# A change to a kernel

A Trainium2 kernel in raw Bass. Each change is traced through the code before it is run; then its result is given, and at the end why.

## The inputs

From the reference program:

~~~python
kernel_name = 'mk_sandwich_d2_jaxref_r8_67a172'
~~~

The reference program's inputs, by name, type and shape:

~~~text
L0_attn_x: float32 [16, 256, 128]
L0_attn_wq: float32 [128, 128]
L0_attn_wkv: float32 [256, 128]
L0_attn_wo: float32 [128, 128]
L0_attn_gamma: float32 [128]
L0_attn_beta: float32 [128]
L0_ffn_in_proj_w: float32 [384, 128]
L0_ffn_in_proj_b: float32 [384]
L0_ffn_out_w: float32 [128, 128]
L0_ffn_out_b: float32 [128]
L0_ffn_ln1_g: float32 [128]
L0_ffn_ln1_b: float32 [128]
L0_ffn_router_w: float32 [8, 128]
L0_ffn_router_b: float32 [8]
L0_ffn_w1: float32 [8, 128, 128]
L0_ffn_b1: float32 [8, 128]
L0_ffn_w2: float32 [8, 128, 128]
L0_ffn_b2: float32 [8, 128]
L0_ffn_ln2_g: float32 [128]
L0_ffn_ln2_b: float32 [128]
L1_attn_ln_g: float32 [128]
L1_attn_ln_b: float32 [128]
L1_attn_W_in: float32 [128, 256]
L1_attn_conv_w: float32 [128, 1, 4]
L1_attn_conv_b: float32 [128]
L1_attn_dt_w: float32 [128, 128]
L1_attn_dt_b: float32 [128]
L1_attn_B_w: float32 [128, 16]
L1_attn_C_w: float32 [128, 16]
L1_attn_log_A: float32 [128]
L1_attn_D_param: float32 [128]
L1_attn_W_out: float32 [128, 128]
L1_ffn_w1_w: float32 [512, 128]
L1_ffn_w1_s: float32 [512]
L1_ffn_w2_w: float32 [512, 128]
L1_ffn_w2_s: float32 [512]
L1_ffn_h1_w: float32 [512, 512]
L1_ffn_h1_s: float32 [512]
L1_ffn_h2_w: float32 [512, 512]
L1_ffn_h2_s: float32 [512]
L1_ffn_w3_w: float32 [128, 512]
L1_ffn_w3_s: float32 [128]
~~~

## The kernel

This version passes the check below. Parts that the changes do not touch are left out, as marked.

~~~python
from contextlib import ExitStack
import concourse.bass as bass
from concourse import mybir
F32 = mybir.dt.float32
BF16 = mybir.dt.bfloat16
F32R = mybir.dt.float32r
U32 = mybir.dt.uint32
ALU = mybir.AluOpType
ACT = mybir.ActivationFunctionType
AX = mybir.AxisListType
P = 128
D = 128
NB, NT = 16, 256
# ... lines 14 to 23 left out
HID = 4
# ... lines 25 to 30 left out
for _name, _n in (("bq", 1), ("bk", 1), ("bv", 1), ("b1", NE), ("ln_g", 1), ("ln_b", 1), ("conv_w", 4), ("conv_b", 1),
                  ("dt_b", 1), ("log_A", 1), ("D_param", 1), ("w1_s", HID), ("w2_s", HID), ("h1_s", HID), ("h2_s", HID)):
# ... lines 33 to 66 left out
class LayerNorm:
# ... lines 68 to 76 left out
    def stats(self, dve, chain, src, l):
        for b in range(self.k):
            last = dve.bn_stats(self.st[l][:, b, :], src(b))
        chain.link(last)
        for b in range(self.k):
            last = dve.bn_aggr(self.mv[l][:, b, :], self.st[l][:, b, :])
        last.then_inc(self.mv_ready, 1)
# ... lines 84 to 105 left out
def build(nc, a, out):
    with ExitStack() as ctx:
# ... lines 108 to 111 left out
        ps = ctx.enter_context(nc.psum_tensor("ps", [P, 8, 512], F32))
# ... lines 113 to 133 left out
        w_m1 = sb("w_m1", [P, HID * D])
        w_m2 = sb("w_m2", [P, HID * D])
        w_h1 = sb("w_h1", [P, HID, HID * D])
        w_h2 = sb("w_h2", [P, HID, HID * D])
# ... lines 138 to 141 left out
        hid = sb("hid", [P, HID, 4 * P])
        ctx.close()
        ctx = outer
        h0_h, h0_l = (sb(n, [P, HID, 4 * P], F32R) for n in ("h0_h", "h0_l"))
        w_m3 = sb("w_m3", [P, HID, D])
        w3_s = sb("w3_s", [P, HID, D])
# ... lines 148 to 215 left out
        a_ln1, a_ln2, a_ln3, b_ln0, b_ln1, b_ln2, b_ln3 = (
            LayerNorm(n, 2, sb, lambda m: outer.enter_context(nc.semaphore(m)))
# ... lines 218 to 220 left out
        wm_h, wm_l = (sb(n, [P, 2, HID * D], F32R) for n in ("wm_h", "wm_l"))
        wh_h, wh_l = (sb(n, [P, 2, HID, HID * D], F32R) for n in ("wh_h", "wh_l"))
        new = lambda m: outer.enter_context(nc.semaphore(m))
        c_ve, c_rs = ([sb(f"{n}{k}", [P, 2, 2]) for k in range(4)] for n in ("c_ve", "c_rs"))
        c_ln1, c_ln2 = (LayerNorm(n, 2, sb, new, 4) for n in ("c_ln1", "c_ln2"))
# ... lines 226 to 243 left out
        c_r = [sb(f"c_r{k}", [P, 2, D]) for k in range(4)]
        h1_h, h1_l = (sb(n, [P, HID, 4 * P], F32R) for n in ("h1_h", "h1_l"))
# ... lines 246 to 254 left out
        hid_behind = sb("hid_behind", [P, HID, 4 * P])
        ctx.close()
        ctx = outer
        last_weights = [(wm_h[:, 0, :], wm_l[:, 0, :], w_m1[:, :]), (wm_h[:, 1, :], wm_l[:, 1, :], w_m2[:, :])]
        for w, whole in ((0, w_h1), (1, w_h2)):
            last_weights += [(wh_h[:, w, m, :], wh_l[:, w, m, :], whole[:, m, :]) for m in range(HID)]
        loads = {
            "a": [(ident[:, :], "c_ident"), (headmask[:, :], "c_headmask"), (vmask[:, :], "c_vmask"),
                  (pp[:, :], "pp"), (wa[:, :, :], "wa")],
            "b": [(rows[:, :, :], "rows"), (stage_f[2][:, :], "c_same"), (stage_f[3][:, :, :], "c_negsel"), (wf[:, :, :], "wf"), (w_router[:, :], "w_router"), (w_e1[:, :, :], "w_e1"), (w_e2[:, :, :], "w_e2"),
                  (b_e2[:, :], "b_e2"), (router_b[:, :, :], "router_b"), (iota[:, :], "c_iota")],
            "c": [(w_in[:, :], "w_in"), (w_dt[:, :], "w_dt"), (w_b[:, :], "w_b"), (w_c[:, :], "w_c"),
                  (w_conv[:, :, :], "conv_r"), (w_bR[:, :, :], "w_bR"), (w_cR[:, :, :], "w_cR"), (w_out[:, :], "w_out"),
                  (bmask[:, :, :, :], "c_bmask"), (cmask[:, :], "c_cmask"), (first[:, :], "c_first")],
            "d": [(w_m1[:, :], "w_m1"), (w_m2[:, :], "w_m2"), (w_h1[:, :, :], "w_h1"), (w_h2[:, :, :], "w_h2"),
                  (w_m3[:, :, :], "w_m3"), (w3_s[:, :, :], "w3_s")],
        }
        W_ALL = {k: 16 * len(v) for k, v in loads.items()}
        W_ALL["a"] += 16 * 2
        SEMS = """a_xn a_xb a_t_ps a_xh a_xl b_xh b_xl a_qk_ps a_v_ps a_qT a_hbd a_vbd a_s_ps a_tau a_m_ps a_msgT a_y_ps
            a_y a_zn a_z a_o a_x a_stored b_xn b_xb b_t_ps b_qk_ps b_v_ps b_kT b_hbd b_vT b_vbd b_s_ps b_sm b_ex
            b_pT b_m_ps b_ctx b_ctxt_ps b_msgT b_y b_y_ps b_zn b_h b_ht_ps b_hT b_hTl b_l_ps b_lg b_le b_hot b_hott_ps b_hotT b_on b_z b_o
            b_x c_xn_ c_t_ps c_xT_ c_in_ps c_zs_ c_xs_ c_dt_ps c_b_ps c_c_ps c_zb_ c_sp_
            c_dt_ c_dec c_bcT c_prod c_g1_ps c_term c_ys c_xd c_cbd c_wall c_wt_ps c_u c_yi1 c_bbd c_xr c_br_ps c_wendT c_st_ps
            c_hs c_hct_ps c_hcT c_yi_ps c_y c_out_ps c_o_ c_x d_xn_ d_t_ps d_xh d_xl d_y_ps d_yr d_o_ d_x d_stored""".split()
        S = {n: sem(n) for n in SEMS}
        he_ps, he_ready, e_done = (sem(n) for n in ("he_ps", "he_ready", "e_done"))
        IN, DT, BR, STATE, PAIRS, BC = 0, 1, 2, 3, 4, 5
        NDB = 2 * NB // 4
        LAST = NDB - 1
        b_sum_read, split_done = sem("b_sum_read"), sem("split_done")
        LATE, HE, ACC = 4, 5, 7
        def msg_ps(b):
            return ps[:, b, 0:2 * G * (BLK + 4)].rearrange("p (k g c) -> p k g c", k=2, c=BLK + 4)
        m_gu_ps, m_gate, m_raw, m_high, m_h0, m_h1_ps, m_h1_high, m_h1, m_h2_ps, m_h2, m_split, m_low = (
            sem(n) for n in ("m_gu_ps", "m_gate", "m_raw", "m_high", "m_h0", "m_h1_ps", "m_h1_high", "m_h1", "m_h2_ps",
                             "m_h2", "m_split", "m_low"))
        def up_bank(b, m):
            if (b, m) in TAIL_UP:
                return TAIL_UP[b, m]
            return 6
        def hidden_bank(b, w, m):
# ... lines 297 to 308 stand in the diff
            return HE if n < -1 else 0
        def nth(b, m):
            return HID * b + m + 1
        x1 = nc.dram_tensor("x1", (NB, NT, D), F32, kind="Internal").ap()
        by_seq = lambda t: t.rearrange("b (h p) d -> (b h) p d", p=P)
        by_step = lambda t: t.rearrange("b (k s) d -> k s b d", s=8)
        def xblk(t, i, c):
            return t[:, bass.ds(i + c, 1), :].rearrange("p o d -> p (o d)")
        def heads(g):
            return slice(BLK * g, BLK * g + BLK)
        def pair_bank(t):
            return BR if t == 0 else BC
        def bank(l, b, lo=0, hi=512):
            return ps[:, 4 * l + b, lo:hi]
        block = ctx.enter_context(nc.Block())
        @block.sync
        def _(sp):
            def load(per, first, issue):
                for l in LANES:
                    issue(0, l)
                with sp.Fori(1, ITER) as i:
                    for l in LANES:
                        sp.wait_ge(x_loaded[l], i * (16 * per) + first)
                        issue(i, l)
            def weights(part):
                for dst, name in loads[part]:
                    sp.dma_start(dst, a[name]).then_inc(w_loaded[part], 16)
            def load_step(src):
                def issue(i, l):
                    for b in range(2):
                        sp.dma_start(xblk(xB, i * 4, 2 * l + b),
                                     by_step(src)[bass.ds(i * 4 + 2 * l + b, 1)].rearrange("o s b d -> (o s) b d")
                                     ).then_inc(x_loaded[l], 16)
                return issue
            for t in range(NB):
                if t >= 2:
                    sp.wait_ge(x_loaded[t % 2], 16 * (t // 2))
                sp.dma_start(x[:, 2 * t:2 * t + 2, :], by_seq(a["x"])[2 * t:2 * t + 2].rearrange("b p d -> p b d")
# ... lines 347 to 362 left out
        def _(pool):
# ... lines 364 to 476 left out
            def stored(t):
                pool.wait_ge(S["c_o_"], t + 1)
                xt = xB[:, 2 * t:2 * t + 2, :]
                pool.tensor_tensor(xt, xt, c_r[t % 4][:, :, :], ALU.add).then_inc(S["c_x"], 1)
# ... lines 481 to 487 left out
                pool.tensor_tensor(xt, xt, d_y[:, :, :], ALU.add).then_inc(S["d_x"], 1)
            def step_c(n, have):
                chain.clear()
                entering, leaving = block_of(n, 4), block_of(n, 7)
                if n == 0:
                    products(1)
                if have(-2):
                    c_ln2.rstd_and_shift(pool, chain, eps, half, minus, (n - 2) % 4, n - 1)
                if entering is not None:
                    input_scale(entering)
# ... lines 498 to 514 left out
            def tail():
                chain.clear()
                output_scale(LAST - 2)
                c_ln2.rstd_and_shift(pool, chain, eps, half, minus, (NB - 1) % 4, NB)
                stored(NB - 1)
                input_scale(LAST)
                for b in (LAST - 2, LAST - 1, LAST):
                    if b > LAST - 2:
# ... lines 523 to 543 left out
        def _(act):
# ... lines 545 to 713 left out
            def output_norm(t):
                m = t % 4
                c_ln2.apply_act(act, lambda b: c_r[m][:, b, :], lambda b: c_r[m][:, b, :], m, t + 1
                                ).then_inc(S["c_o_"], 1)
            def states_out(t):
                act.wait_ge(S["c_hct_ps"], t + 1)
                act.activation(flat3(hcT[t % 2][:, :, :]), ps[:, STATE, :], ACT.Copy).then_inc(S["c_hcT"], 1)
# ... lines 721 to 735 left out
                if place == 1 and n == NB - 1:
                    decays(0)
            def weight_heads(n):
                if n == 0:
                    act.wait_ge(w_loaded["d"], W_ALL["d"])
                    act.wait_ge(S["b_x"], NB)
                for hi, lo, w in last_weights[2 * n:2 * n + 2]:
                    act.activation(hi, w, ACT.Copy).then_inc(m_split, 1)
            def turned_tokens(b):
                act.wait_ge(S["d_t_ps"], b + 1)
                if b == 0:
                    act.wait_ge(m_low, 2)
                act.activation(d_xh[:, :], ps[:, turned_bank(b), :], ACT.Copy).then_inc(S["d_xh"], 1)
            def gated(b, m):
                act.wait_ge(m_gu_ps, nth(b, m))
                act.activation(gate[m % 2][:, :], ps[:, up_bank(b, m), :], ACT.Silu, scale=vec("w1_s", m)).then_inc(m_gate, 1)
            def high0(b, m):
                if b == 0 and m == 0:
                    act.wait_ge(m_low, 2 + HID)
                act.wait_ge(m_raw, nth(b, m))
                act.activation(h0_h[:, m, :], raw[m % 2][:, :], ACT.Copy).then_inc(m_high, 1)
            def hidden1(b, m):
                act.wait_ge(m_h1_ps, nth(b, m))
                if m >= 2:
                    act.wait_ge(m_h1, nth(b, m - 2))
                chain.link(act.activation(raw[m % 2][:, :], ps[:, hidden_bank(b, 0, m), :], ACT.Gelu, scale=vec("h1_s", m)))
                act.activation(h1_h[:, m, :], raw[m % 2][:, :], ACT.Copy).then_inc(m_h1_high, 1)
            def hidden2(b, m):
                act.wait_ge(m_h2_ps, nth(b, m))
                dst = hid_behind if b >= LAST - 1 else hid
                act.activation(dst[:, m, :], ps[:, hidden_bank(b, 1, m), :], ACT.Gelu, scale=vec("h2_s", m)).then_inc(m_h2, 1)
            def step_c(n, have):
                chain.clear()
                entering, middle, ending = block_of(n, 4), block_of(n, 5), block_of(n, 6)
                if n == 0:
                    in_and_out(1)
                if have(1):
                    parts_of_step(n + 1)
                if have(2):
# ... lines 775 to 797 stand in the diff
                if entering is not None:
                    turned_tokens(entering)
# ... lines 800 to 820 stand in the diff
                    hidden1(middle, 3)
                if have(2):
                    in_and_out(n + 2)
                if n < 5:
                    weight_heads(n)
# ... lines 826 to 837 stand in the diff
                hidden1(b, 0)
                hidden1(b, 1)
                turned_tokens(c)
                hidden1(b, 2)
                hidden1(b, 3)
                gated(c, 0)
                gated(c, 1)
                high0(c, 0)
                high0(c, 1)
                for m in range(HID):
                    hidden2(b, m)
                gated(c, 2)
                gated(c, 3)
                high0(c, 2)
                high0(c, 3)
                for m in range(HID):
                    hidden1(c, m)
                for m in range(HID):
                    hidden2(c, m)
            for n in range(-6, NB + 1):
                step_b(n, n % 4, within(n))
                fill(n, 1)
            for n in range(0, NB + 1):
                step_c(n, within(n))
            tail()
        @block.vector
        def _(dve):
            chain = Chain(dve, dve_chain)
            dve.wait_ge(w_loaded["a"], W_ALL["a"])
            dve.tensor_copy(band[:, :], stage_f[1][:, :]).then_inc(cast_ready, 1)
            def split(dst_h, dst_l, src, done, before):
                dve.tensor_copy(dst_h, src).then_inc(done, 1)
                dve.wait_ge(done, before + 1)
                dve.tensor_tensor(dst_l, src, dst_h.bitcast(F32), ALU.subtract).then_inc(done, 1)
            def low_part(l, b, n, high, done):
                dve.wait_ge(high, n)
                dve.tensor_tensor(xl[l][:, :], ps[:, b, 0:NT], xh[l][:, :].bitcast(F32), ALU.subtract).then_inc(done, 1)
            def values(l, b, done):
# ... lines 876 to 886 left out
            def step_a(n, l, have):
                chain.clear()
                o = 1 - l
                if have(-1):
# ... lines 891 to 895 left out
                    a_ln2.stats(dve, chain, lambda b: t_y[o][:, b, :], o)
# ... lines 897 to 905 left out
                if have(3):
                    dve.wait_ge(x_loaded[o], 16 * ((n + 3) // 2 + 1))
                    a_ln1.stats(dve, chain, lambda b: x[:, 2 * n + 6 + b, :], o)
# ... lines 909 to 913 left out
                if have(-1):
                    dve.wait_ge(S["a_z"], n)
                    a_ln3.stats(dve, chain, lambda b: t_z[o][:, b, :], o)
# ... lines 917 to 929 left out
            def late_filling(n, q, have):
# ... lines 931 to 934 left out
                b_ln1.stats(dve, chain, lambda b: t_y[l][:, b, :], l)
# ... lines 936 to 973 left out
                b_ln0.stats(dve, chain, lambda b: xblk(xB, n * 2, 12 + b), l)
# ... lines 975 to 987 left out
            def step_b(n, q, have):
# ... lines 989 to 995 left out
                if have(2):
# ... lines 997 to 1000 left out
                    b_ln1.stats(dve, chain, lambda b: t_y[l][:, b, :], l)
# ... lines 1002 to 1040 left out
                if have(-1):
                    dve.wait_ge(S["b_z"], n)
                    b_ln3.stats(dve, chain, lambda b: t_z[o][:, b, :], o)
                if have(6):
# ... lines 1045 to 1048 left out
                    b_ln0.stats(dve, chain, lambda b: xblk(xB, n * 2, 12 + b), l)
# ... lines 1050 to 1082 left out
                if have(0):
                    b_ln2.stats(dve, chain, lambda b: t_yo[l][:, b, :], l)
# ... lines 1085 to 1111 left out
            def terms(t, k):
                l = t % 2
                if k == 0:
                    dve.wait_ge(S["c_wall"], t + 1)
                    if t + 1 < NB:
                        dve.wait_ge(S["c_bcT"], t + 2)
                dve.wait_ge(S["c_g1_ps"], 2 * t + k + 1)
                w = wall[l][:, :, :, :].rearrange("p c s t -> p s c t")
                split = lambda v: v.rearrange("p s (g c) t -> p s g c t", g=4)[:, :, 2 * k:2 * k + 2]
                dve.tensor_tensor(split(term[l][:, 0:HALF * PAIR].rearrange("p (s c t) -> p s c t", s=HALF, t=CH)),
                                  split(w[:, HALF:CH]),
                                  ps[:, PAIRS:PAIRS + 2, 0:WIDE].rearrange("p g (s c t) -> p s g c t", s=HALF, t=CH), ALU.mult)
                dve.tensor_tensor(split(term[l][:, HALF * PAIR:].rearrange("p (s c t) -> p s c t", s=HALF, t=HALF)),
                                  split(w[:, 0:HALF, :, HALF:CH]),
                                  ps[:, PAIRS:PAIRS + 2, WIDE:BC_AT].rearrange("p g (s c t) -> p s g c t", s=HALF, t=HALF),
                                  ALU.mult).then_inc(S["c_term"], 1)
            def add_sums(t):
                l = t % 2
                dve.wait_ge(S["c_ys"], t + 1)
                dve.wait_ge(S["c_yi1"], t + 1)
                chain.link(dve.tensor_tensor(yi[l][:, :], yi[l][:, :], term[l][:, (HALF - 1) * PAIR:HALF * PAIR], ALU.add))
            def gated(t):
                l = t % 2
                dve.wait_ge(S["c_zs_"], t + 1)
                by_chunk = lambda v: v.rearrange("p (k s t) -> p k s t", k=2, t=CH)
                dve.tensor_tensor(ya[l][:, :].rearrange("p (k t s) -> p k s t", k=2, t=CH), by_chunk(yi[l][:, :]),
                                  by_chunk(zs[t % 4][:, :]), ALU.mult).then_inc(S["c_y"], 1)
# ... lines 1139 to 1146 left out
            def summed_steps(t):
                l = t % 2
                dve.tensor_tensor_scan(cdt[l][:, :], first[:, :], dt[l][:, :], 0.0, ALU.mult, ALU.add
                                       ).then_inc(S["c_dt_"], 1)
            def statistics(t):
                dve.wait_ge(S["b_x"], t + 1)
                c_ln1.stats(dve, chain, lambda b: xblk(xB, 2 * t, b), t % 4)
            def weighted_input(t):
                l = t % 2
                dve.tensor_tensor(wall[l][:, :, CH - 1, :], dt[l][:, :].rearrange("p (c t) -> p c t", t=CH),
                                  xs[l][:, :].rearrange("p (c t) -> p c t", t=CH), ALU.mult).then_inc(S["c_u"], 1)
# ... lines 1158 to 1165 left out
            def states(t):
                l = t % 2
                dve.wait_ge(S["c_st_ps"], t + 1)
                state = ps[:, STATE, :].rearrange("p (n c) -> p n c", c=NCH)
                chain.link(dve.tensor_tensor(hc[l][:, :, NB:NCH], hd[:, :, :], state[:, :, 0:NB], ALU.add))
                chain.link(dve.tensor_tensor(hd[:, :, :], hc[l][:, :, NB:NCH], decay(t, 1), ALU.mult))
                dve.tensor_tensor(hc[1 - l][:, :, 0:NB], hd[:, :, :], state[:, :, NB:NCH], ALU.add).then_inc(S["c_hs"], 1)
            def residual(t):
                m = t % 4
                dve.wait_ge(S["c_out_ps"], t + 1)
                dve.wait_ge(S["c_xr"], t + 1)
                if t >= 4:
                    dve.wait_ge(S["c_x"], t - 3)
                chain.link(dve.tensor_tensor(c_r[m][:, :, :], blocks(ps[:, DT, 0:NT]), c_xn[m][:, :, :], ALU.add))
            def inputs_by_chunk(t):
                dve.wait_ge(S["c_br_ps"], t + 1)
                dve.tensor_tensor(flat3(bbd[t % 2][:, :, :]), ps[:, BR, :], bmask[:, :, :, :].rearrange("p k n c -> p (k n c)"),
                                  ALU.mult).then_inc(S["c_bbd"], 1)
            def fill(n):
                if n == NB - 1:
# ... lines 1186 to 1188 left out
                    summed_steps(0)
                    weighted_input(0)
                    inputs_by_chunk(0)
            def tokens_in(b):
                dve.wait_ge(S["c_x"], 2 * b + 2)
                d_ln1.stats(dve, chain, lambda i: xblk(xB, 4 * b, i), 0)
            def tokens_normed(b):
                d_ln1.apply(dve, lambda i: d_xn[:, i, :], lambda i: xblk(xB, 4 * b, i), 0, b + 1).then_inc(S["d_xn_"], 1)
            def tokens_low(b):
                dve.wait_ge(S["d_xh"], b + 1)
                dve.tensor_tensor(d_xl[:, :], ps[:, turned_bank(b), :], d_xh[:, :].bitcast(F32), ALU.subtract
                                  ).then_inc(S["d_xl"], 1)
            def raised(b, m):
                dve.wait_ge(m_gate, nth(b, m))
                if m >= 2:
                    dve.wait_ge(m_h0, nth(b, m - 2))
                elif b >= 1:
                    dve.wait_ge(m_h1, nth(b - 1, m + 2))
                dve.scalar_tensor_tensor(out=raw[m % 2][:, :], in0=ps[:, up_bank(b, m) + 1, :], scalar=vec("w2_s", m),
                                         in1=gate[m % 2][:, :], op0=ALU.mult, op1=ALU.mult).then_inc(m_raw, 1)
            def low0(b, m):
                if b == 0 and m == 0:
                    dve.wait_ge(m_low, 2 + 2 * HID)
                dve.wait_ge(m_high, nth(b, m))
                dve.tensor_tensor(h0_l[:, m, :], raw[m % 2][:, :], h0_h[:, m, :].bitcast(F32), ALU.subtract).then_inc(m_h0, 1)
            def low1(b, m):
                dve.wait_ge(m_h1_high, nth(b, m))
                dve.tensor_tensor(h1_l[:, m, :], raw[m % 2][:, :], h1_h[:, m, :].bitcast(F32), ALU.subtract).then_inc(m_h1, 1)
            def scaled(b):
                dve.wait_ge(S["d_y_ps"], b + 1)
                if b >= 1:
                    dve.wait_ge(S["d_x"], b)
                dve.tensor_tensor(flat3(d_y[:, :, :]), ps[:, last_bank(b), :], flat3(w3_s[:, :, :]), ALU.mult
                                  ).then_inc(S["d_yr"], 1)
            def tokens_out(b):
                dve.wait_ge(S["d_yr"], b + 1)
                d_ln2.stats(dve, chain, lambda i: d_y[:, i, :], 0)
            def output_normed(b):
                d_ln2.apply(dve, lambda i: d_y[:, i, :], lambda i: d_y[:, i, :], 0, b + 1).then_inc(S["d_o_"], 1)
            def step_c(n, have):
                chain.clear()
                entering, middle, ending, leaving = (block_of(n, k) for k in (4, 5, 6, 7))
                if entering is not None:
                    tokens_in(entering)
                if have(2):
# ... lines 1234 to 1239 stand in the diff
                if have(0):
                    decay_products(n)
# ... lines 1242 to 1307 stand in the diff
            def tail():
# ... lines 1309 to 1315 stand in the diff
                low0(b, 1)
                raised(b, 3)
                low0(b, 2)
                low0(b, 3)
                output_normed(b - 1)
                tokens_in(c)
                low1(b, 0)
                tokens_normed(c)
                low1(b, 1)
                tokens_low(c)
                low1(b, 2)
                low1(b, 3)
                raised(c, 0)
                raised(c, 1)
                low0(c, 0)
                low0(c, 1)
                raised(c, 2)
                raised(c, 3)
                low0(c, 2)
                low0(c, 3)
                scaled(b)
                tokens_out(b)
                for m in range(HID):
                    low1(c, m)
                output_normed(b)
                scaled(c)
                tokens_out(c)
                output_normed(c)
            for n in range(-6, NB + 1):
                if NB - 3 <= n < NB - 1:
                    conv_input(n - (NB - 3))
                step_b(n, n % 4, within(n))
                if NB - 5 <= n < NB - 1:
                    statistics(n - (NB - 5))
            for n in range(0, NB + 1):
                step_c(n, within(n))
            tail()
        @block.tensor
        def _(pe):
# ... lines 1355 to 1486 left out
            def step_b(n, q, have):
# ... lines 1488 to 1560 left out
                if have(3):
                    if have(1):
                        pe.wait_ge(S["b_hotT"], n + 2)
                    elif have(2):
# ... lines 1565 to 1585 left out
            def step_size(t):
                if t >= 3:
                    pe.wait_ge(c_ln2.mv_ready, t - 2)
                if t >= 1:
                    pe.wait_ge(S["c_cbd"], t)
                pe.matmul(ps[:, DT, 0:NT], w_dt[:, :], xs[t % 2][:, :], start=True, stop=True).then_inc(S["c_dt_ps"], 1)
            def turned_input(t):
                if t >= 1:
                    pe.wait_ge(S["c_zs_"], t)
                turn(IN, c_xq[t % 2], 2, S["c_xn_"], t + 1, S["c_t_ps"])
            def from_states(t):
                l = t % 2
                pe.wait_ge(S["c_hcT"], t + 1)
                pe.wait_ge(S["c_cbd"], t + 1)
                by_group = lambda v: v.rearrange("p (c g t) -> p g c t", g=4, t=CH)
                for g in range(4):
                    last = pe.matmul(by_group(ps[:, STATE, 0:NT])[:, g], hcT[l][:, g, :], by_group(cbd[l][:, :])[:, g],
                                     start=True, stop=True)
                last.then_inc(S["c_yi_ps"], 1)
            def outputs_by_chunk(t):
                pe.wait_ge(S["c_zb_"], t + 1)
                pe.matmul(ps[:, DT, NT:2 * NT], flat3(w_cR[:, :, :]), xs[t % 2][:, :], start=True, stop=True
                          ).then_inc(S["c_c_ps"], 1)
            def convolved(t):
                l = t % 2
                if t == 0:
                    pe.wait_ge(zero_ready, 2)
                pe.wait_ge(S["c_xT_"], t + 1)
                by_chunk = lambda v: v.rearrange("p (c t) -> p c t", t=CH)
                for k in range(4):
                    pe.matmul(by_chunk(ps[:, IN, 0:NT]), w_conv[:, k, :], c_xT[l][:, :, k:k + CH],
                              start=(k == 0), stop=(k == 3))
                pe.matmul(by_chunk(ps[:, IN, NT:2 * NT]), w_in[:, D:2 * D], c_xT[l][:, :, 3:3 + CH],
                          start=True, stop=True).then_inc(S["c_in_ps"], 1)
            def chunk_weights(t):
                pe.wait_ge(S["c_wall"], t + 1)
                if t >= 1:
                    pe.wait_ge(S["c_yi1"], t)
                for c in range(2):
                    last = pe.transpose(ps[:, STATE, P * c:P * c + P],
                                        wall[t % 2][:, 16 * c:16 * c + 16, :, CH - 1].rearrange("p c s -> p (c s)"), ident[:, :])
# ... lines 1627 to 1632 stand in the diff
                last.then_inc(S["c_br_ps"], 1)
            def chunk_states(t):
                l = t % 2
                pe.wait_ge(S["c_bbd"], t + 1)
                pe.wait_ge(S["c_wendT"], t + 1)
                for c in range(2):
                    dst = ps[:, STATE, :].rearrange("p (n c) -> p n c", c=NCH)[:, :, 16 * c:16 * c + 16]
                    last = pe.matmul(dst, wendT[l][:, c, :], bbd[l][:, c, :].rearrange("p (n c) -> p n c", c=16),
                                     start=True, stop=True)
                last.then_inc(S["c_st_ps"], 1)
            def projected(t):
                pe.wait_ge(S["c_y"], t + 1)
                if t + 2 < NB:
                    pe.wait_ge(S["c_cbd"], t + 3)
                out_tokens(DT, ya[t % 2], w_out[:, :], S["c_out_ps"])
            def pairs(t, k):
                l = t % 2
                if k == 0:
                    pe.wait_ge(S["c_prod"], t + 1)
                if t == 0 and k == 0:
                    pe.wait_ge(b_sum_read, NB)
                else:
                    pe.wait_ge(S["c_term"], 2 * t + k)
                for g in range(2):
                    part = heads(2 * k + g)
                    last = pe.matmul(ps[:, PAIRS + g, 0:BC_AT], ones[part, :], prod[l][part, :], start=True, stop=True)
                last.then_inc(S["c_g1_ps"], 1)
            def turned_states(t):
                pe.wait_ge(S["c_hs"], t + 1)
                for g in range(4):
                    last = pe.transpose(ps[:, STATE, P * g:P * g + P],
                                        flat3(hc[t % 2][:, :, :]).rearrange("p (m g) -> p g m", g=4)[:, g, :], ident[:, :])
                last.then_inc(S["c_hct_ps"], 1)
            def fill(n, place):
                if place == 0 and n == NB - 3:
                    turned_input(0)
                if place == 1 and n == NB - 3:
                    convolved(0)
                if place == 0 and n == NB - 2:
                    in_and_out(0)
                    step_size(0)
                    turned_input(1)
                if place == 1 and n == NB - 2:
                    outputs_by_chunk(0)
                    convolved(1)
                    inputs_by_chunk(0)
            def gate_and_up(b, m):
                if m == 0:
# ... lines 1681 to 1689 stand in the diff
                cols = slice(P * m, P * m + P)
                for w in range(2):
                    last = product(ps[:, up_bank(b, m) + w, :], wm_h[:, w, cols], wm_l[:, w, cols], d_xh[:, :], d_xl[:, :], True)
                last.then_inc(m_gu_ps, 1)
            def hidden(b, w, m):
                src_h, src_l, ready, done = ((h0_h, h0_l, m_h0, m_h1_ps), (h1_h, h1_l, m_h1, m_h2_ps))[w]
                if m == 0:
                    if b == 0:
                        pe.wait_ge(m_low, 2 + HID * (w + 1))
                    pe.wait_ge(ready, nth(b, HID - 1))
                elif m >= 2 and b < LAST - 1:
                    pe.wait_ge((m_h1_high, m_h2)[w], nth(b, m - 2))
                for k in range(HID):
                    last = product(ps[:, hidden_bank(b, w, m), :], wh_h[:, w, k, P * m:P * m + P],
                                   wh_l[:, w, k, P * m:P * m + P], src_h[:, k, :], src_l[:, k, :], k == 0)
# ... lines 1705 to 1710 stand in the diff
                        last = pe.matmul(ps[:, last_bank(b), P * c:P * c + P], src[:, k, P * c:P * c + P], w_m3[:, k, :],
                                         start=(k == 0), stop=(k == HID - 1))
                last.then_inc(S["d_y_ps"], 1)
            def tokens_turned(b):
                if 1 <= b < LAST:
                    pe.wait_ge(m_h2, nth(b - 1, HID - 2))
                turn(turned_bank(b), d_xn, 4, S["d_xn_"], b + 1, S["d_t_ps"])
            def step_c(n, have):
                entering, middle, ending = block_of(n, 4), block_of(n, 5), block_of(n, 6)
                if have(1):
                    in_and_out(n + 1)
                    step_size(n + 1)
                if have(2):
                    turned_input(n + 2)
                if have(-1):
# ... lines 1726 to 1754 stand in the diff
                if ending is not None:
# ... lines 1756 to 1767 stand in the diff
                    hidden(middle, 0, 2)
# ... lines 1769 to 1779 stand in the diff
                tokens_turned(c)
                hidden(b, 0, 2)
                hidden(b, 0, 3)
                gate_and_up(c, 0)
                gate_and_up(c, 1)
                for m in range(HID):
                    hidden(b, 1, m)
                gate_and_up(c, 2)
                gate_and_up(c, 3)
                last_product(b)
                for m in range(HID):
                    hidden(c, 0, m)
                for m in range(HID):
                    hidden(c, 1, m)
                last_product(c)
            for n in range(-6, NB + 1):
                step_b(n, n % 4, within(n))
            pairs(0, 0)
            for n in range(0, NB + 1):
                step_c(n, within(n))
            tail()
def lay_out(inp):
    import numpy as np
    f = np.float32
    v = {k: np.asarray(t) for k, t in inp.items()}
    p = np.arange(P)
    r = {"x": v["L0_attn_x"]}
    wkv = v["L0_attn_wkv"].reshape(16, 2, HD, D)
    by_head = lambda t: t.reshape(D, G, 4, HD).transpose(0, 2, 1, 3).reshape(D, D)
    r["wa"] = np.stack([v["L0_attn_wq"].T, wkv[:, 0].reshape(D, D).T, by_head(wkv[:, 1].reshape(D, D).T),
                        v["L0_attn_wo"].T], 1)
    wi = v["L0_ffn_in_proj_w"]
    r["wf"] = np.stack([wi[0:D].T, wi[D:2 * D].T, by_head(wi[2 * D:].T), v["L0_ffn_out_w"].T], 1)
    r["w_router"] = v["L0_ffn_router_w"].T
    r["w_e1"] = v["L0_ffn_w1"].transpose(2, 0, 1)
    r["w_e2"] = v["L0_ffn_w2"].transpose(2, 0, 1)
    r["b_e2"] = v["L0_ffn_b2"]
    r["rows"] = np.broadcast_to(np.stack([v[n] for n in (
        "L0_attn_gamma", "L0_attn_beta", "L0_ffn_out_b", "L0_ffn_ln1_g", "L0_ffn_ln1_b", "L0_ffn_ln2_g",
# ... lines 1819 to 1821 left out
    blk = lambda t: t.reshape(HID, P).T
# ... lines 1823 to 1837 left out
    for n, k in (("w_h1", "h1_w"), ("w_h2", "h2_w"), ("w_m3", "w3_w")):
        t = v["L1_ffn_" + k].T
        r[n] = t.reshape(HID, P, t.shape[1]).transpose(1, 0, 2)
    r["w3_s"] = np.broadcast_to(v["L1_ffn_w3_s"][None, None, :], (P, HID, D))
# ... lines 1842 to 1870 left out
~~~

## The check

Each version is built for the chip and then run in the instruction-level simulator with its race detector on. The run must end, and the outputs must be finite and agree with the reference within bounds. A version can fail by a data race, a semaphore race, a deadlock, NaN or inf, wrong values, a read of memory that it has not written, or a refusal by the build. The simulator fills memory that was never written with NaN and refuses most reads of bytes that still belong to an earlier tile.

## Change 1, to the kernel above

~~~diff
--- before.py
+++ after.py
@@ -297,12 +297,12 @@
             if b >= LAST - 1:
                 return TAIL_HIDDEN[b - LAST + 1][w][m]
             return 6 + m % 2
-        TAIL_UP = {(LAST - 1, 1): 4, (LAST - 1, 2): 2, (LAST - 1, 3): 0, (LAST, 0): 2, (LAST, 1): 4, (LAST, 2): 2, (LAST, 3): 4}
+        TAIL_UP = {(LAST - 1, 2): 4, (LAST - 1, 3): 2, (LAST, 0): 2, (LAST, 1): 4, (LAST, 2): 2, (LAST, 3): 4}
         TAIL_HIDDEN = (((6, 7, 0, 1), (6, 7, 0, 1)), ((7, 0, 1, 2), (3, 4, 5, 7)))
         def turned_bank(b):
             return 2 if b == LAST else 6
         def last_bank(b):
-            return {LAST - 1: 6, LAST: 0}.get(b, 7)
+            return {LAST - 1: 6, LAST: 0}.get(b, BR)
         def block_of(n, behind):
             return (n - behind) // 2 if n >= behind and (n - behind) % 2 == 0 and n <= NB else None
         def qkv(n):
@@ -775,23 +775,19 @@
                     transposed_input(n + 2)
                 if have(1):
                     log_part(n + 1)
-                if middle is not None:
-                    gated(middle, 0)
                 if have(0):
                     skip_path(n)
                 if middle is not None:
-                    high0(middle, 0)
-                    gated(middle, 1)
+                    high0(middle, 1)
+                    gated(middle, 2)
                 if ending is not None:
                     hidden2(ending, 0)
                 if have(2):
                     normed(n + 2)
                 if ending is not None:
                     hidden2(ending, 1)
-                if have(0) and middle is None:
+                if middle is None and have(0):
                     chunk_weights(n)
-                if middle is not None:
-                    high0(middle, 1)
                 if ending is not None:
                     hidden2(ending, 2)
                     hidden2(ending, 3)
@@ -800,21 +796,29 @@
                 if have(2):
                     silus(n + 2)
                 if middle is not None:
-                    gated(middle, 2)
+                    high0(middle, 2)
+                    gated(middle, 3)
                     if have(0):
                         chunk_weights(n)
-                    high0(middle, 2)
-                    gated(middle, 3)
                     high0(middle, 3)
+                if entering is not None:
+                    gated(entering, 0)
+                    if have(-2):
+                        output_norm(n - 2)
+                    if have(0):
+                        states_out(n)
+                    gated(entering, 1)
                 if have(1):
                     decays(n + 1)
+                if entering is not None:
+                    high0(entering, 0)
                 if middle is not None:
                     hidden1(middle, 0)
-                if have(-2):
+                if entering is None and have(-2):
                     output_norm(n - 2)
                 if middle is not None:
                     hidden1(middle, 1)
-                if have(0):
+                if entering is None and have(0):
                     states_out(n)
                 if middle is not None:
                     hidden1(middle, 2)
@@ -826,12 +830,9 @@
             def tail():
                 chain.clear()
                 b, c = LAST - 1, LAST
-                gated(b, 0)
                 output_norm(NB - 1)
-                gated(b, 1)
-                high0(b, 0)
+                high0(b, 1)
                 gated(b, 2)
-                high0(b, 1)
                 gated(b, 3)
                 high0(b, 2)
                 high0(b, 3)
@@ -1234,6 +1235,8 @@
                     conv_input(n + 2)
                 if leaving is not None:
                     tokens_out(leaving)
+                if middle is not None:
+                    raised(middle, 1)
                 if ending is not None:
                     low1(ending, 2)
                     low1(ending, 3)
@@ -1242,66 +1245,53 @@
                 if have(-1):
                     from_states(n - 1)
                 if middle is not None:
-                    raised(middle, 0)
+                    low0(middle, 0)
+                    low0(middle, 1)
+                    raised(middle, 2)
                 if have(0):
                     terms(n, 0)
-                if entering is None and middle is None and have(0):
-                    terms(n, 1)
-                if entering is None and middle is None and have(-1):
-                    add_sums(n - 1)
                 if have(1):
                     step_size(n + 1)
-                if middle is not None:
-                    low0(middle, 0)
-                    raised(middle, 1)
                 if entering is not None:
                     tokens_normed(entering)
                 if have(1):
                     outputs_by_chunk(n + 1)
-                if (entering is not None or middle is not None) and have(0):
+                if middle is not None:
+                    low0(middle, 2)
+                    if have(1):
+                        summed_steps(n + 1)
+                    raised(middle, 3)
+                if have(0):
                     terms(n, 1)
                 if middle is not None:
-                    low0(middle, 1)
-                if entering is None and middle is None and have(-1):
-                    gated(n - 1)
-                if have(1):
+                    low0(middle, 3)
+                elif have(1):
                     summed_steps(n + 1)
-                if n < 4 and have(4):
-                    statistics(n + 4)
-                if have(1):
-                    weighted_input(n + 1)
-                if middle is not None:
-                    raised(middle, 2)
-                if (entering is not None or middle is not None) and have(-1):
+                if have(-1):
                     add_sums(n - 1)
                     gated(n - 1)
-                if middle is not None:
-                    low0(middle, 2)
-                    raised(middle, 3)
+                if have(1):
+                    weighted_input(n + 1)
                 if leaving is not None:
                     output_normed(leaving)
                 if have(0):
                     carried(n)
-                if n < 4 and have(-1):
+                if have(1):
+                    inputs_by_chunk(n + 1)
+                if have(-1):
                     residual(n - 1)
-                if have(0) and n < 4:
-                    states(n)
-                if have(1):
-                    inputs_by_chunk(n + 1)
-                if middle is not None:
-                    low0(middle, 3)
-                if n >= 4 and have(-1):
-                    residual(n - 1)
-                if have(0) and n >= 4:
+                if have(0):
                     states(n)
                 if entering is not None:
                     tokens_low(entering)
+                if have(4):
+                    statistics(n + 4)
+                if entering is not None:
+                    raised(entering, 0)
+                if have(-1):
+                    c_ln2.stats(dve, chain, lambda b: c_r[(n - 1) % 4][:, b, :], (n - 1) % 4)
                 if ending is not None:
                     scaled(ending)
-                if n >= 4 and have(4):
-                    statistics(n + 4)
-                if have(-1):
-                    c_ln2.stats(dve, chain, lambda b: c_r[(n - 1) % 4][:, b, :], (n - 1) % 4)
                 if middle is not None:
                     low1(middle, 0)
                     low1(middle, 1)
@@ -1309,7 +1299,6 @@
                 chain.clear()
                 b, c = LAST - 1, LAST
                 tokens_out(b - 1)
-                raised(b, 0)
                 raised(b, 1)
                 low0(b, 0)
                 raised(b, 2)
@@ -1627,6 +1616,8 @@
                 last.then_inc(S["c_wt_ps"], 1)
             def inputs_by_chunk(t):
                 pe.wait_ge(*((S["c_bbd"], t) if t >= 1 else (S["c_bcT"], 1)))
+                if t >= 8 and t % 2 == 0:
+                    pe.wait_ge(S["d_yr"], t // 2 - 3)
                 for c in range(2):
                     last = pe.matmul(ps[:, BR, NT * c:NT * c + NT], xs[t % 2][:, P * c:P * c + P], flat3(w_bR[:, :, :]),
                                      start=True, stop=True)
@@ -1681,9 +1672,9 @@
                     if b == 0:
                         pe.wait_ge(m_low, 2)
                     pe.wait_ge(S["d_xl"], b + 1)
-                    if b >= 1:
-                        pe.wait_ge(S["d_yr"], min(b, LAST - 1))
-                elif b < LAST - 1:
+                    if 1 <= b < LAST:
+                        pe.wait_ge(m_h2, nth(b - 1, HID - 1))
+                elif b < LAST - 1 or b == LAST - 1 and m == 1:
                     pe.wait_ge(m_raw, nth(b, m - 1))
                 elif b == LAST and m >= 2:
                     pe.wait_ge(m_raw, nth(b, m - 2))
@@ -1705,6 +1696,8 @@
                 last.then_inc(done, 1)
             def last_product(b):
                 pe.wait_ge(m_h2, nth(b, HID - 1))
+                if b < LAST - 1:
+                    pe.wait_ge(S["c_bbd"], min(2 * b + 8, NB))
                 src = hid_behind if b >= LAST - 1 else hid
                 for c in range(4):
                     for k in range(HID):
@@ -1726,29 +1719,31 @@
                     from_states(n - 1)
                 if ending is not None:
                     hidden(ending, 1, 0)
-                if have(0):
-                    pairs(n, 1)
                 if have(1):
                     outputs_by_chunk(n + 1)
                 if middle is not None:
-                    gate_and_up(middle, 1)
+                    gate_and_up(middle, 2)
                 if have(2):
                     convolved(n + 2)
                 if middle is not None:
-                    gate_and_up(middle, 2)
+                    if have(1):
+                        inputs_by_chunk(n + 1)
+                    gate_and_up(middle, 3)
+                if have(0):
+                    pairs(n, 1)
                 if ending is not None:
                     hidden(ending, 1, 1)
                 if have(0):
                     chunk_weights(n)
-                if have(1):
+                if middle is None and have(1):
                     inputs_by_chunk(n + 1)
-                if middle is not None:
-                    gate_and_up(middle, 3)
                 if ending is not None:
                     hidden(ending, 1, 2)
                 if have(0):
                     chunk_states(n)
                 if middle is not None:
+                    if have(1):
+                        pairs(n + 1, 0)
                     hidden(middle, 0, 0)
                 if have(-1):
                     projected(n - 1)
@@ -1756,12 +1751,10 @@
                     hidden(ending, 1, 3)
                 if entering is not None:
                     tokens_turned(entering)
-                if have(1):
+                if middle is None and have(1):
                     pairs(n + 1, 0)
                 if middle is not None:
                     hidden(middle, 0, 1)
-                if ending is not None:
-                    last_product(ending)
                 if have(0):
                     turned_states(n)
                 if middle is not None:
@@ -1769,11 +1762,16 @@
                     hidden(middle, 0, 3)
                 if entering is not None:
                     gate_and_up(entering, 0)
+                if ending is not None:
+                    last_product(ending)
+                if entering is not None:
+                    gate_and_up(entering, 1)
             def tail():
                 b, c = LAST - 1, LAST
                 pe.wait_ge(c_ln2.mv_ready, NB)
                 pe.wait_ge(S["c_term"], 2 * NB)
-                for m in range(1, HID):
+                pe.wait_ge(S["d_yr"], LAST - 1)
+                for m in range(2, HID):
                     gate_and_up(b, m)
                 hidden(b, 0, 0)
                 hidden(b, 0, 1)
~~~

### Trace

1. Hunks in order.
 - Banks: `TAIL_UP` puts (6,1) on default banks 6/7, (6,2) on 4/5, (6,3) on 2/3. `last_bank` for b<6 moves from 7 to BR=2.
 - ACT: `gated(b,0)`, `gated(b,1)` and `high0(b,0)` move into the entering (even) step, ahead of or around `output_norm`, `states_out` and `decays`. The ACT tail shrinks.
 - DVE: `raised(b,0)` moves to the entering step and `raised(b,1)` to the head of the middle step. `low0`, `terms`, `summed_steps`, `statistics` and `inputs_by_chunk` are reordered. The DVE tail drops `raised(b,0)`.
 - PE: `inputs_by_chunk` gains a `d_yr` wait, `gate_and_up` m=0 swaps `d_yr` for `m_h2`, and m=1 of block 6 waits on `m_raw`. `last_product` gains a `c_bbd` wait. Blocks are reordered, and the tail gains `d_yr >= 6`.

2. Trips. NB=16, LAST=7. Even n has entering e=(n-4)/2 and ending g=(n-6)/2=e-1. Odd n has middle (n-5)/2 and leaving (n-7)/2. At n=16, e=6 and g=5. The tail handles 6 and 7, and the leaving part of 5.

3. Is bank 2 safe between `inputs_by_chunk` and `last_product`? At n=6, g=0, the wait is `c_bbd >= min(8,16)`. DVE `inputs_by_chunk(7)` brings it to 8 in that same step, so BR has been read. At n=12, g=3, the wait is 14 = n+2. At n=16, g=5, min(18,16)=16, reached at n=14. DVE issues `inputs_by_chunk(n+1)` before `raised(e,0)` and `scaled(g)`, so this wait makes no cycle.

4. Is bank 2 overwritten before `scaled(g)` reads it? The next writer is PE `inputs_by_chunk(n+2)` in step n+1, with even t=n+2, waiting `d_yr >= t//2-3` = g+1. For t=8 that is 1 (g=0); for t=14 it is 4 (g=3). After g=4 (n=14) there is no t=16, so the next writer is `last_product(5)`, which does not name `d_yr`. It waits for all of `m_h2` for block 5. That follows PE `hidden(5,1,*)`, which waits on `m_h1` from DVE `low1(5,*)`. Before those, at n=15, DVE executed `tokens_out(4)` with `dve.wait_ge(S["d_yr"], 5)`. The chain is complete through semaphores.

5. Removed `d_yr` wait in `gate_and_up(b,0)`: it protected bank 7 from `scaled`. Bank 7 now last holds `hidden(b-1,1,3)`, read by `hidden2(b-1,3)`. The new wait `m_h2 >= nth(b-1,3)` covers it. Bank 6 last holds the turned tokens, covered by `d_xl >= b+1`, which follows `d_xh`. `tokens_turned` overwrites bank 6 after `m_h2 >= nth(b-1,2)`. For b=7 the branch has no such wait, but banks 2/3 are treated in step 8.

6. Even-step cycle check, n=6, e=1, g=0.
 - PE: `turned_states(6)`, `gate_and_up(1,0)`, `last_product(0)`, `gate_and_up(1,1)`.
 - ACT: `gated(1,0)`, `output_norm(4)`, `states_out(6)`, `gated(1,1)`, `decays(7)`, `high0(1,0)`.
 - DVE: `states(6)`, `tokens_low(1)`, `statistics(10)`, `raised(1,0)`, `c_ln2.stats(5)`, `scaled(0)`.
 `turned_states` needs `c_hs` 7 from `states(6)`, and `gate_and_up(1,0)` needs `d_xl`. `raised(1,0)` needs gate(1,0), and `gate_and_up(1,1)` needs `m_raw` nth(1,0), which is available without `scaled`. `output_norm(4)` uses statistics from step 5. Everything advances in that order.

7. Buffers touched early. `raised(1,0)` writes `raw[0]`, whose last user is `low1(0,2)`; the `m_h1 >= nth(0,2)` wait stands, and `low1(0,2)` ran early in n=6. `gated(b,2)` writes `gate[0]` after ACT passed `high0(b,0)`, which waited on `raised(b,0)`; `gated(b,3)` follows `high0(b,1)` likewise. `high0(e,0)` overwrites `h0_h[:,0]`. ACT had waited for `m_h1_ps` of hidden m=3 in `hidden1(e-1,3)`, so PE is finished with it. At b=0 the wait `m_low >= 6` needs heads issued by n=2, so `weight_heads(4)` being later on ACT does not block it. `low0(0,0)` at n=5 needs `m_low` 10, with heads from the end of n=4. The Pool lines that make the lows are left out.

8. Tail. PE waits `mv_ready` 16, `c_term` 32 and `d_yr` 6.
 - (6,2) takes banks 4/5, free after the terms.
 - (6,3) takes 2/3. Bank 2 was read by `scaled(5)`. STATE was read by DVE `from_states(15)` ahead of it, and `states_out(15)` was awaited by PE `from_states(15)`.
 - `hidden(6,0,0)` waits `m_h0` nth(6,3), which follows `raised(6,3)`. So banks 6/7 from (6,1), and 2/3, are drained before `tokens_turned(7)` writes bank 2.
 - `hidden(6,0,2)` and `hidden(6,0,3)` use banks 0 and 1; bank 1 was read by `residual(15)` before `mv_ready` 16.
 - (7,0) on 2/3 waits `d_xl` 8.
 - Counts: `m_raw`, `m_gate`, `m_high` for block 6 are m=0 at n=16, then 1, 2, 3 in the tail, so `nth` stays consistent. DVE `raised(6,2)` follows `low0(6,0)`, and `raised(6,3)` follows `low0(6,1)`.

9. Odd-step cycle, n=7, middle 1. DVE: `raised(1,1)`, `low0(1,0)`, `low0(1,1)`, `raised(1,2)`, `terms(7,0)`, `step_size(8)`. `raised(1,2)` needs PE `gate_and_up(1,2)`, issued after `outputs_by_chunk(8)`, which waits `c_zb_ >= 9`. Would `c_zb_` come from DVE `step_size(8)`, which now stands behind `raised(1,2)`? That would be a deadlock. The incrementing line is left out. ACT `parts_of_step(8)` and `log_part(8)`, both ahead of `high0(1,1)`, are possible producers. The printed lines leave this unresolved.

10. Rest of n=7. `convolved(9)` lets ACT reach `silus(9)`, then `high0(1,2)`. DVE `low0(1,2)`, `summed_steps(8)`, then `raised(1,3)` meet `gate_and_up(1,3)`, whose predecessor PE `inputs_by_chunk(8)` needs `c_bbd` 8 and `d_yr` 1, both from n=6. `pairs(7,1)` needs `c_term` 15 from `terms(7,0)`. `terms(7,1)` follows, then `chunk_weights(7)` for ACT, `high0(1,3)` and `low0(1,3)`. `pairs(8,0)` needs `c_term` 16 and Pool's `c_prod` 9. `hidden(1,0,0)` needs `m_h0` nth(1,3). `projected(6)` needs `gated(6)`, issued after `low0(1,3)`. The order closes, apart from the unseen Pool order.

11. Small moves. `statistics(n+4)` for n<4 now follows `states`, as it did for n>=4. `add_sums` directly before `gated` keeps its `chain.link`. `weighted_input(n+1)` still follows `step_size(n+1)`. In `decays(n+1)` behind `states_out(n)`, nothing printed on DVE in that step waits on it.

12. Weighing. The riskiest new access is `last_product` in bank 2. It is closed by `c_bbd` before the write, and by `d_yr >= t//2-3` or the `tokens_out` chain after it. The remaining exposure is the left-out producer of `c_zb_` and the Pool order. No printed line yields a fault, so the forecast is that the version passes.

Verdict before the run: it passes the check (chance of passing: 77 in 100).

### Result

The version passed the check.

## Why change 1 passed

A near version failed with a data race:

~~~text
PsumBankConflict: PSUM bank conflict (core 0): DVE READ(ps) and the earlier PE WRITE(ps) both use PSUM bank 2, partitions 0-31, and nothing orders them: the earlier instruction is PE instruction #4977 and engine DVE is only synchronized with PE instructions through #4962.
Prior Instruction I-13399 :  PE Matmult out=[dt.float32@ps_set+1024:[[4096, 128], [1, 512]]] in=[dt.float32r@d_xl_set:[[512, 128], [1, 512]], dt.float32r@wm_h_set+384:[[1024, 128], [1, 128]]] start_tensor_calc=False stop_tensor_calc=True tile_size=(128, 128) tile_position=(0, 0) 
[cut]
~~~

From that version to this one:

~~~diff
--- before.py
+++ after.py
@@ -1771,4 +1771,5 @@
                 pe.wait_ge(c_ln2.mv_ready, NB)
                 pe.wait_ge(S["c_term"], 2 * NB)
+                pe.wait_ge(S["d_yr"], LAST - 1)
                 for m in range(2, HID):
                     gate_and_up(b, m)
~~~

The easiest place to break is bank 2 at the start of the PE tail. `last_bank` now gives `BR` (bank 2) for blocks below `LAST - 1`, so `last_product(5)` fills bank 2 and DVE `scaled(5)` reads it. `TAIL_UP` sends `(LAST - 1, 3)` to banks 2 and 3, so `gate_and_up(6, 3)` writes the same bank next.

At n = 16, DVE issues `c_ln2.stats` for 15 before `scaled(5)`, so `pe.wait_ge(c_ln2.mv_ready, NB)` says nothing about that read. The `c_term` wait and the `m_raw` wait of `gate_and_up(6, 1)` are also met earlier. `gate_and_up(6, 2)` and `(6, 3)` take no wait of their own. Only `pe.wait_ge(S["d_yr"], LAST - 1)` orders the write: `scaled(5)` raises `d_yr` to 6.

The near version lacks exactly that line. Its message names a PE write at `ps_set+1024` (1024 / 512 = bank 2) with `wm_h_set+384` (m = 3), which is `gate_and_up(6, 3)`. The DVE read is not named; it is likely `scaled(5)`. The rule comes from the message and from the Trainium skill's PSUM page: two engines on one bank and quadrant must be ordered by a semaphore. On a chip, `scaled(5)` could read overwritten or colliding data (not run).

The trace in hindsight. The forecast was right. Step 8 came nearest: it lists `d_yr` 6 and says "Bank 2 was read by `scaled(5)`", but never says that this wait is the only order. Step 4 stops at the write by `last_product(5)` and does not ask who writes bank 2 after `scaled(5)`; step 12 then names the `last_product` access as riskiest and omits the tail write.

Step 8 is false in "`m_raw`, `m_gate`, `m_high` for block 6 are m=0 at n=16, then 1, 2, 3 in the tail". For `m_gate`, both m = 0 and m = 1 are raised at n = 16, because `gated(entering, 1)` stands in that step; the tail has only 2 and 3.

Steps 7, 9 and 10 lean on left-out lines. The pass settles the `c_zb_` and Pool-order doubts as far as deadlock in the simulator goes.

To carry over. When a result moves to another PSUM bank and its reader is reordered behind the statistics whose semaphore guarded the tail, find the next writer of that bank in the tail and check that it waits on the reader's own semaphore, or that its waits cover the read through a chain of other semaphores.
